# A change to a kernel

A Trainium2 kernel in raw Bass. Each change is traced through the code before it is run; then its result is given, and at the end why.

## The inputs

From the reference program:

~~~python
kernel_name = 'mk_adaln_d4_jaxref_r8_b0ee57'
~~~

The reference program's inputs, by name, type and shape:

~~~text
L0_attn_x: float32 [2, 1024, 128]
L0_attn_in_proj_w: float32 [4, 384, 128]
L0_attn_in_proj_b: float32 [4, 384]
L0_attn_out_proj_w: float32 [4, 128, 128]
L0_attn_out_proj_b: float32 [4, 128]
L0_attn_ffn1_w: float32 [4, 512, 128]
L0_attn_ffn1_b: float32 [4, 512]
L0_attn_ffn2_w: float32 [4, 128, 512]
L0_attn_ffn2_b: float32 [4, 128]
L0_attn_ln1_w: float32 [4, 128]
L0_attn_ln1_b: float32 [4, 128]
L0_attn_ln2_w: float32 [4, 128]
L0_attn_ln2_b: float32 [4, 128]
L0_attn_final_w: float32 [128]
L0_attn_final_b: float32 [128]
L0_ffn_gate_w: float32 [16, 128]
L0_ffn_expert_w: float32 [16, 128, 128]
L0_ffn_expert_b: float32 [16, 128]
L0_c: float32 [2, 128]
L0_wmod: float32 [128, 768]
L1_attn_Wq: float32 [128, 128]
L1_attn_bq: float32 [128]
L1_attn_Wk: float32 [128, 128]
L1_attn_bk: float32 [128]
L1_attn_Wv: float32 [128, 128]
L1_attn_bv: float32 [128]
L1_attn_Wo: float32 [128, 128]
L1_attn_bo: float32 [128]
L1_attn_nrope_freq: float32 [1]
L1_ffn_router_w: float32 [8, 128]
L1_ffn_router_bias: float32 [8]
L1_ffn_sw1: float32 [128, 256]
L1_ffn_sw3: float32 [128, 256]
L1_ffn_sw2: float32 [256, 128]
L1_ffn_ew1: float32 [8, 128, 128]
L1_ffn_ew2: float32 [8, 128, 128]
L1_c: float32 [2, 128]
L1_wmod: float32 [128, 768]
L2_attn_diff: float32 [4, 128, 128]
L2_attn_h_in_proj_w: float32 [512, 128]
L2_attn_h_conv_w: float32 [256, 4]
L2_attn_h_conv_b: float32 [256]
L2_attn_h_x_proj_w: float32 [40, 256]
L2_attn_h_dt_proj_w: float32 [256, 8]
L2_attn_h_dt_proj_b: float32 [256]
L2_attn_h_A_log: float32 [256, 16]
L2_attn_h_D_param: float32 [256]
L2_attn_h_out_proj_w: float32 [128, 256]
L2_attn_d_in_proj_w: float32 [512, 128]
L2_attn_d_conv_w: float32 [256, 4]
L2_attn_d_conv_b: float32 [256]
L2_attn_d_x_proj_w: float32 [40, 256]
L2_attn_d_dt_proj_w: float32 [256, 8]
L2_attn_d_dt_proj_b: float32 [256]
L2_attn_d_A_log: float32 [256, 16]
L2_attn_d_D_param: float32 [256]
L2_attn_d_out_proj_w: float32 [128, 256]
L2_ffn_gate_w: float32 [8, 128]
L2_ffn_gate_b: float32 [8]
L2_ffn_w1: float32 [8, 128, 128]
L2_ffn_b1: float32 [8, 128]
L2_ffn_w2: float32 [8, 128, 128]
L2_ffn_b2: float32 [8, 128]
L2_ffn_w3: float32 [8, 128, 128]
L2_ffn_b3: float32 [8, 128]
L2_c: float32 [2, 128]
L2_wmod: float32 [128, 768]
L3_attn_Wq: float32 [128, 128]
L3_attn_bq: float32 [128]
L3_attn_Wk: float32 [128, 128]
L3_attn_bk: float32 [128]
L3_attn_Wv: float32 [128, 128]
L3_attn_bv: float32 [128]
L3_attn_Wo: float32 [128, 128]
L3_attn_bo: float32 [128]
L3_ffn_router_w1: float32 [128, 128]
L3_ffn_router_w2: float32 [128, 16]
L3_ffn_w1: float32 [16, 128, 256]
L3_ffn_w2: float32 [16, 128, 256]
L3_ffn_w3: float32 [16, 256, 128]
L3_c: float32 [2, 128]
L3_wmod: float32 [128, 768]
~~~

## The kernel

This version passes the check below. Parts that the changes do not touch are left out, as marked.

~~~python
from contextlib import ExitStack, contextmanager
import numpy as np
import concourse.bass as bass
from concourse import mybir
F32 = mybir.dt.float32
BF16 = mybir.dt.bfloat16
U32 = mybir.dt.uint32
ALU = mybir.AluOpType
ACT = mybir.ActivationFunctionType
AX_X = mybir.AxisListType.X
P = 128
B, T = 2, 1024
N = B * T
CH = 512
NCH = N // CH
NBLK = N // P
HEADS, DH = 16, 8
NEG = -1.0e30
LN_EPS = 1e-5
PAIR_ROWS = 9 * DH
BIAS_ROWS = 6
MAX_ROWS = 3
S1_ROWS = PAIR_ROWS + BIAS_ROWS
S2_ROWS = S1_ROWS + MAX_ROWS
GROUP = 4
NGRP = HEADS // GROUP
QB = T // P
STACKS = 3
TURN_LAG = 6
FIRST_AHEAD = 10
PROB_STEPS = 3
L3_PROB_STEPS = 4
PV_LAG = 2
LAYERS = 4
HALF_SLOTS = (4, 3)
LEAD_FROM, LEAD_TO = 0.6, 1.12
# ... lines 37 to 42 stand in the diff
                  ("bq", 1), ("bk", 1), ("bo", 1), ("b1", 4), ("b2", 1),
                  ("ln1w", 1), ("ln1b", 1), ("ln2w", 1), ("ln2b", 1)):
    L0_COLS[_name] = (_at, _at + _w)
    _at += _w
L0_WIDTH = _at
_used = {}
def sbuf(nc, name, shape, dt=F32):
    n = _used[name] = _used.get(name, 0) + 1
    return nc.sbuf_tensor(f"sb_{name}_{n}", shape, dt)
@contextmanager
def phase(nc, *names):
    with ExitStack() as ctx:
        sems = [ctx.enter_context(nc.semaphore(n)) for n in names]
        with nc.Block(no_gpsimd_drain=True) as block:
            yield (block, *sems)
        numbers = sorted(s.num for s in sems)
        cuts = [i for i in range(1, len(numbers)) if numbers[i] != numbers[i - 1] + 1]
        for a, b in zip([0, *cuts], [*cuts, len(numbers)]):
            nc.all_engine_barrier(sems_to_clear=range(numbers[a], numbers[b - 1] + 1))
def chunk(t, c):
    return t[:, c * CH:(c + 1) * CH]
def wide(ap, n):
    return ap.unsqueeze(len(ap.shape)).to_broadcast([*ap.shape, n])
class Memory:
    pass
def setup(nc, M, D, ctx):
    def sb(name, shape, dt=F32):
        return ctx.enter_context(sbuf(nc, name, shape, dt))
    M.x = sb("x_T", [P, N])
    M.h = sb("h_T", [P, N])
    M.mean = sb("mean_weights", [P, P])
    M.ident = sb("ident", [P, P])
    M.ones = sb("ones_weights", [P, P])
    M.identb = sb("ident_bf16", [P, P], BF16)
    M.mask_kq = sb("mask_kq", [P, P], BF16)
    M.mask_row = sb("mask_row", [P, T])
    M.eps = sb("eps", [P, 1])
    M.mod = sb("mod", [P, 4, 6, B])
    M.ps = ctx.enter_context(nc.psum_tensor("ps", [P, 8, CH], F32))
    with ExitStack() as tmp:
        wmod = tmp.enter_context(sbuf(nc, "wmod", [P, 4, 6 * P], F32))
        cT = tmp.enter_context(sbuf(nc, "c_T", [P, 4, B], F32))
        cs = tmp.enter_context(sbuf(nc, "silu_c", [P, 4, B], F32))
        sg = tmp.enter_context(sbuf(nc, "gate_sign", [P, 4, B], F32))
        ab = tmp.enter_context(sbuf(nc, "gate_abs", [P, 4, B], F32))
        with phase(nc, "loaded", "zeroed", "consts", "silu_ready", "mod_ps", "mod_sb", "gates") as (
                block, loaded, zeroed, consts, silu_ready, mod_ps, mod_sb, gates):
            @block.sync
            def _(sp):
                sp.dma_start(cT[:], D["c_T"].rearrange("p (l b) -> p l b", b=B)).then_inc(loaded, 16)
                sp.dma_start(wmod[:], D["wmod"].rearrange("p (l n) -> p l n", l=4)).then_inc(loaded, 16)
                sp.dma_start(M.x[:], D["x_T"]).then_inc(loaded, 16)
                sp.wait_ge(loaded, 48)
            @block.gpsimd
            def _(pool):
                pool.memset(M.mean[:], 1.0 / P).then_inc(consts, 1)
                pool.memset(M.eps[:], LN_EPS).then_inc(consts, 1)
                pool.memset(M.ones[:], 1.0).then_inc(consts, 1)
                for t in (M.ident, M.identb, M.mask_kq, M.mask_row):
                    pool.memset(t[:], 0.0).then_inc(zeroed, 1)
                pool.wait_ge(zeroed, 4)
                for t in (M.ident, M.identb):
                    pool.affine_select(out=t[:], in_=t[:], compare_op=ALU.not_equal, fill=1.0, base=0,
                                       pattern=[[-1, P]], channel_multiplier=1).then_inc(consts, 1)
                pool.affine_select(out=M.mask_row[:, T - P:T], in_=M.mask_row[:, T - P:T], compare_op=ALU.is_ge, fill=NEG,
                                   base=0, pattern=[[-1, P]], channel_multiplier=1).then_inc(consts, 1)
                pool.affine_select(out=M.mask_kq[:], in_=M.mask_kq[:], compare_op=ALU.is_ge, fill=NEG, base=0,
                                   pattern=[[1, P]], channel_multiplier=-1).then_inc(consts, 1)
                pool.wait_ge(consts, 7)
            @block.scalar
            def _(act):
                act.wait_ge(loaded, 48)
                act.activation(cs[:], cT[:], ACT.Silu).then_inc(silu_ready, 1)
            @block.tensor
            def _(pe):
                pe.wait_ge(loaded, 48)
                pe.wait_ge(silu_ready, 1)
                for layer in range(4):
                    for part in range(6):
                        at = (layer * 6 + part) * B
# ... lines 123 to 229 left out
class Attention:
    def __init__(self, nc, D, ctx):
# ... lines 232 to 242 left out
        self.loads.append((self.pick[:].rearrange("p g r -> p (g r)"), D["pick_sums"]))
# ... lines 244 to 352 left out
def attention_core(nc, M, A, q_aux):
# ... lines 354 to 366 left out
    first_items.append((NG - 1, None))
    reads_before = [sum(u is not None for _, u in first_items[:k]) for k in range(len(first_items) + 1)]
    slots, at = [], 0
    for n, u in first_items:
        width = 1 if u is not None and u % QB < 4 else 2
        slots.append((at % S1_BANKS, width))
# ... lines 373 to 376 left out
    earlier = []
    for k in range(len(first_items)):
# ... lines 379 to 386 left out
        earlier.append(need)
# ... lines 388 to 399 left out
    with ExitStack() as tmp:
# ... lines 401 to 407 left out
        with phase(nc, *names, "cleared", "first_ready", "first_read", "max_split", "turn_ready", "turn_read",
# ... lines 409 to 437 left out
            def _(pe):
                def first(k):
                    n, u = first_items[k]
                    if "read" in earlier[k]:
                        pe.wait_ge(first_read, earlier[k]["read"])
                    if "turn" in earlier[k]:
                        pe.wait_ge(turn_read, earlier[k]["turn"])
# ... lines 445 to 475 left out
                def weigh(n, t):
                    half, kb = STEPS[t]
                    b, g = groups[n]
                    pe.wait_ge(exp_done, GROUP * (NST * n + t + 1))
                    if kb == 0:
                        if n or half:
                            pe.wait_ge(o_saved, 2 * n + half)
                        else:
                            pe.wait_ge(cleared, 1)
                    a = max(kb * P - half * CH, 0)
                    for j in range(GROUP):
                        mm = pe.matmul(M.ps[32 * j:32 * j + DH + 1, O_BANK, a:CH],
                                       A.v[:, b * QB + kb, GROUP * g + j, :],
                                       prob[:, (NST * n + t) % L3_PROB_STEPS, j, a:CH],
                                       start=kb == 0, stop=kb == 4 * half + 3)
                    mm.then_inc(pv_done, 1)
                k = 0
                while k < HEAD:
                    first(k)
                    k += 1
                for st in range(NG * NST):
                    for j in range(GROUP):
                        second(st // NST, st % NST, j)
                        while k < issued[GROUP * st + j]:
                            first(k)
                            k += 1
                    if st >= PV_LAG:
                        weigh((st - PV_LAG) // NST, (st - PV_LAG) % NST)
                while k < len(first_items):
                    first(k)
                    k += 1
                for st in range(NG * NST - PV_LAG, NG * NST):
                    weigh(st // NST, st % NST)
# ... lines 509 to 649 left out
class Plan:
    S1_NS, DVE_FIX, PV_SWITCH = 0.42, 70, 200
    def __init__(self, layers):
# ... lines 653 to 655 left out
        self.NT = len(self.tasks)
        self.kbs = [4 * half + 4 for _, _, half, _ in self.tasks]
        self.slot, self.use = [], []
        seen = [0, 0]
        for _, _, half, _ in self.tasks:
            self.slot.append(seen[half] % HALF_SLOTS[half])
            self.use.append(seen[half] // HALF_SLOTS[half])
# ... lines 663 to 671 left out
    def lay_first(self):
        self.first = [(tau, *piece) for tau in range(self.NT) for piece in self.pieces(tau)]
        self.task_first, self.task_end, at = [], [], 0
        for tau in range(self.NT):
            self.task_first.append(at)
            at += len(self.pieces(tau))
            self.task_end.append(at)
        cost = [hi - lo + self.DVE_FIX for _, _, _, lo, hi in self.first]
        self.reach = [0]
        for c in cost:
            self.reach.append(self.reach[-1] + c)
        self.group_cost = self.reach[-1] / (self.NT / 2)
# ... lines 684 to 697 left out
    def lay_steps(self):
# ... lines 699 to 722 left out
        def take(q, end):
# ... lines 724 to 739 left out
            if at[q] < len(items[q]):
                ready[q] = end + items[q][at[q]][1]
            return name, q, norm_of.get(q)
        self.steps = []
        now = 0.0
        def add(task=None, t=None, units=(), first=(0, 0), cost=0.0):
# ... lines 746 to 752 left out
            self.steps.append(dict(task=task, t=t, units=list(units), first=first, side=side, end=now))
        while any(at[q] < len(items[q]) for q in (0, 1)):
            add(cost=0.3)
        steps = [(tau, t) for tau in range(self.NT) for t in range(self.kbs[tau])]
        weight = []
        for tau, t in steps:
            units, width = self.units_of(tau, t)
            weight.append(sum(len(u) * width + self.DVE_FIX for u in units))
        per_group = sum(weight) / (self.NT / 2)
        def target(p):
# ... lines 763 to 765 left out
            while self.reach[k] > want + 1e-6:
# ... lines 767 to 770 left out
        def due_turns(k):
            nonlocal turned
            out = []
            while turned < self.NT and (k >= self.task_end[turned] + TURN_LAG or k == len(self.first)):
                out.append(("turn", turned))
                turned += 1
            return out
        head = target(0.0)
        while k < head:
            lo, hi = k, min(k + HEAD_BATCH, head)
            k = hi
            add(units=[("turn", x[1], None, hi) for x in due_turns(k)], first=(lo, hi),
                cost=sum(self.reach[i + 1] - self.reach[i] for i in range(lo, hi)) / 960)
        done = 0.0
        for st, (tau, t) in enumerate(steps):
            units, width = self.units_of(tau, t)
            lo, rows = k, []
            for u in units:
                done += (len(u) * width + self.DVE_FIX) / per_group
                k = target(done)
                rows.append(("exp", tau, u, k))
                rows += [("turn", x[1], None, k) for x in due_turns(k)]
            mask = 0.06 * GROUP if width < CH or t == 4 * self.tasks[tau][2] else 0.0
            cost = 4 * width * 0.42e-3 + mask + 4 * width * 0.42e-3 + 0.2 + sum(
                self.first[i][4] - self.first[i][3] for i in range(lo, k)) * 0.42e-3
            add(tau, t, rows, (lo, k), cost)
            if t == self.kbs[tau] - 1 and tau % NGRP == NGRP - 1:
                ready[tau // NGRP + 4] = now + O_TIMES[5]
        while any(at[q] < len(items[q]) for q in range(NQ)):
            add(cost=0.3)
        assert k == len(self.first) and turned == self.NT
        self.count()
    def count(self):
        self.unit_exp_end, self.turn_unit, self.task_last_unit, self.step_of = {}, {}, {}, {}
        self.side_index, self.side_of, self.turn_step, first_step = {}, {}, {}, {}
        self.step_index, self.norm_end, self.second_norm = {}, {}, {}
        self.part_of, part_step, side_step = {}, {}, {}
        st = v = m = 0
        for s, step in enumerate(self.steps):
            step["units_at"] = v
            lo, hi = step["first"]
            for kind, tau, heads, _ in step["units"]:
                if kind == "turn":
                    self.turn_unit[tau], self.turn_step[tau] = v, s
                else:
                    self.task_last_unit[tau] = v
                    self.unit_exp_end[(tau, step["t"])] = v
                v += 1
            for k in range(lo, hi):
                first_step[k] = s
            if step["task"] is not None:
                self.step_index[(step["task"], step["t"])] = st
                self.step_of[(step["task"], step["t"])] = s
                self.last_core = s
                st += 1
            step["side_after"] = (len(step["units"]) - 1) // 2
            step["side_first"] = hi
            if step["task"] is not None:
                step["side_first"] = min(step["units"][step["side_after"]][3] + 2, hi)
            if step["side"]:
                name, q, n = step["side"]
                step["m"] = m
                side_step[(name, q)] = s
                if name == "mean":
                    self.second_norm[n] = q >= 4 and (name, q) not in self.side_of
                if name != "down0":
                    self.side_index[step["side"]] = m
                    self.side_of[(name, q)] = m
                    m += 1
                if name in ("up3", "v"):
                    self.norm_end[n] = m
                if name in ("q", "k"):
                    self.part_of[(name, q)] = len(self.part_of)
                    part_step[(name, q)] = s
        self.v_side = {q: i for (name, q), i in self.side_of.items() if name == "v"}
        self.splits, total, self.split_at = [], 0, {}
        for tau in range(self.NT):
            total += 4
            self.splits.append(total)
            self.split_at.setdefault(first_step[self.task_end[tau] - 1], []).append(tau)
        def later(s, us):
            s0 = s
# ... lines 853 to 858 stand in the diff
        for tau in range(self.NT):
            l, b, half, g = self.tasks[tau]
            duty.setdefault(self.turn_step[tau] + 1, []).append((0, "rows", tau))
            saved = self.last_core
            if tau + 1 < self.NT:
                saved = self.step_of[(tau + 1, 1)]
                self.saves.setdefault(saved, []).append(tau)
            duty.setdefault(saved + 1, []).append((1, "out", tau))
            if g == NGRP - 1:
                c = tau // NGRP
                duty.setdefault(later(saved, O_TIMES[0]), []).append((2, "heads", c))
                self.recip_at.setdefault(later(saved, O_TIMES[1]), []).append(c)
                duty.setdefault(later(saved, O_TIMES[2]), []).append((2, "recips", c))
                duty.setdefault(later(saved, O_TIMES[3]), []).append((2, "spread", c))
                self.norm_at.setdefault(later(saved, O_TIMES[4]), []).append(c)
            q = tau // NGRP
            s = max(part_step[("q", q)], part_step[("k", q)]) + 3
            if self.use[tau]:
# ... lines 877 to 882 stand in the diff
        for l in range(1, self.layers):
            s = side_step[("down1", 4 * (l - 1) + 3)] + 1 if l >= 2 else 0
            duty.setdefault(s, []).append((5, "weights", l))
        self.duties = [sorted(duty.get(s, []), key=lambda x: x[0]) for s in range(max(duty) + 1)]
def decoder(nc, M, D, W, alibi):
    plan = Plan(LAYERS)
    steps, tasks = plan.steps, plan.tasks
    S2_BANK, RING, O_BANK, SIDE = 3, 3, 6, 7
    ROWS = 4 * GROUP
    def col(l, name):
        a, b = L0_COLS[name]
        return W[:, l % 2, a:b]
    with ExitStack() as tmp:
        def sb(name, shape, dt=F32):
            return tmp.enter_context(sbuf(nc, name, shape, dt))
        va = sb("v_first_half", [P, 2, B, 4, HEADS, DH + 1])
        vb = sb("v_second_half", [P, B, 4, HEADS, DH + 1])
        qst = [sb(f"q_stack_half{h}", [S2_ROWS, HALF_SLOTS[h], GROUP, CH], BF16) for h in range(2)]
        kst = [sb(f"k_stack_half{h}", [S2_ROWS, HALF_SLOTS[h], h + 1, GROUP, CH], BF16) for h in range(2)]
        prob = sb("prob", [P, PROB_STEPS, GROUP, CH])
        junk = sb("masked_scores", [P, 3, CH], BF16)
        rowmax = sb("row_max", [P, 3, 2, ROWS])
        mrest = sb("max_rest", [P, ROWS])
        m3 = sb("max_parts", [P, 2, 3, ROWS], BF16)
        turned = sb("max_rows", [3 * ROWS, 2, P], BF16)
        o_raw = sb("o_raw", [P, 2, CH])
        o_all = sb("o_heads", [P, 2, CH])
        o_sum = sb("o_sums", [P, 2, CH])
        sums = sb("sum_blocks", [P, 2, CH // 8])
        sqr = sb("ln_squares", [P, 2, CH])
        var_ = sb("ln_variance", [P, 2, 4])
        rstd = sb("ln_rstd", [P, 2, 4])
        power = sb("ln_power", [P, 4])
        hid = sb("ffn_hidden", [P, 4, CH])
        full = sb("qk_full", [P, 2, CH])
        parts = sb("qk_parts", [P, 2, 3, CH], BF16)
        def z(q):
            at = (q % 4) * CH
            return M.x[:, at:at + CH]
        def h_of(n):
            return M.h[:, (n % 2) * CH:(n % 2 + 1) * CH]
        def cen(n):
            return M.h[:, (2 + n % 2) * CH:(3 + n % 2) * CH]
        def v_of(l, b, kb):
            return va[:, l % 2, b, kb] if kb < 4 else vb[:, b, kb - 4]
        def place(tau, t):
            half = tasks[tau][2]
            a = max(t * P - half * CH, 0)
            return a, CH - a, t >= 4 * half
        names = ([f"stack{h}_in{s}" for h in range(2) for s in range(HALF_SLOTS[h])]
                 + [f"rows{h}_in{s}" for h in range(2) for s in range(HALF_SLOTS[h])])
        with phase(nc, *names, "cleared", "ones_set", "first_ready", "first_done", "max_split", "s2_ready", "unit_done",
                   "pv_done", "o_saved", "o_out0", "o_out1", "o_in0", "o_in1", "recip_ready", "recip_out0", "recip_out1",
                   "recip_in0", "recip_in1", "o_normed", "side_ready", "side_free",
                   "squared", "rstd_ready", "normed", "gelu_done", "hi_ready", "rest_ready", "mid_ready", "lo_ready",
                   "parts_out0", "parts_out1", "weights_in", "aux_in") as (block, *sems):
            n0 = HALF_SLOTS[0]
            stack_in = (sems[:n0], sems[n0:n0 + HALF_SLOTS[1]])
            sems = sems[sum(HALF_SLOTS):]
            rows_in = (sems[:n0], sems[n0:n0 + HALF_SLOTS[1]])
            (cleared, ones_set, first_ready, first_done, max_split, s2_ready, unit_done, pv_done, o_saved, o_out0,
             o_out1, o_in0, o_in1, recip_ready, recip_out0, recip_out1, recip_in0, recip_in1, o_normed, side_ready, side_free, squared, rstd_ready, normed, gelu_done, hi_ready,
             rest_ready, mid_ready, lo_ready, parts_out0, parts_out1, weights_in, aux_in) = sems[sum(HALF_SLOTS):]
            o_out, o_in, parts_out = (o_out0, o_out1), (o_in0, o_in1), (parts_out0, parts_out1)
            recip_out, recip_in = (recip_out0, recip_out1), (recip_in0, recip_in1)
            @block.sync
            def _(sp):
                def max_rows(tau):
                    l, b, half, g = tasks[tau]
                    s = plan.slot[tau]
                    sp.wait_ge(unit_done, plan.turn_unit[tau] + 1)
                    for part in range(3):
                        row = S1_ROWS + part
                        sp.dma_start(qst[half][row:row + 1, s, :, :].rearrange("o j (i q) -> o (j i) q", i=4),
                                     turned[ROWS * part:ROWS * (part + 1), tau % 2, :]).then_inc(rows_in[half][s], 16)
                def o_rows(tau):
                    c, g = divmod(tau, NGRP)
                    p = c % 2
                    sp.wait_ge(o_saved, tau + 1)
                    if c >= 2 and g == 0:
# ... lines 963 to 1037 left out
            def _(pe):
                def first(k):
# ... lines 1040 to 1042 left out
                    if k == plan.task_first[tau]:
# ... lines 1044 to 1058 left out
                    if t == 0 and heads[0] == 0:
                        pe.wait_ge(rows_in[half][s], 48 * (plan.use[tau] + 1))
                    if v >= RING:
                        pe.wait_ge(unit_done, v - RING + 1)
                    a, w, diag = place(tau, t)
                    n = len(heads)
                    bank = M.ps[:, S2_BANK + v % RING, 0:n * w]
                    if n > 1:
                        pe.matmul(bank.rearrange("p (j q) -> p j q", j=n)[:, :, 0:P], M.identb[:],
                                  M.mask_kq[:].unsqueeze(1).to_broadcast([P, n, P]), start=True, stop=False)
                    for x, j in enumerate(heads):
                        for lo in range(0, w, P if n > 1 else w):
                            hi = lo + (P if n > 1 else w)
                            mm = pe.matmul(bank[:, x * w + lo:x * w + hi],
                                           kst[half][0:S2_ROWS, s, t // 4, j, t % 4 * P:(t % 4 + 1) * P],
                                           qst[half][0:S2_ROWS, s, j, a + lo:a + hi], start=n == 1,
                                           stop=x == n - 1 and hi == w and (n > 1 or not diag))
                    if n == 1 and diag:
                        mm = pe.matmul(bank[:, 0:P], M.identb[:], M.mask_kq[:], start=False, stop=True)
                    mm.then_inc(s2_ready, 1)
                def weigh(tau, t):
                    l, b, half, g = tasks[tau]
                    st = plan.step_index[(tau, t)]
                    pe.wait_ge(unit_done, plan.unit_exp_end[(tau, t)] + 1)
                    if t == 0:
                        pe.wait_ge(side_free, plan.v_side[tau // NGRP] + 1)
                        if tau:
                            pe.wait_ge(o_saved, tau)
                        else:
                            pe.wait_ge(cleared, 1)
                            pe.wait_ge(ones_set, 3)
                    a, w, diag = place(tau, t)
                    for j in range(GROUP):
                        mm = pe.matmul(M.ps[32 * j:32 * j + DH + 1, O_BANK, a:CH], v_of(l, b, t)[:, GROUP * g + j, :],
                                       prob[:, st % PROB_STEPS, j, a:CH], start=t == 0, stop=t == plan.kbs[tau] - 1)
                    mm.then_inc(pv_done, 1)
                def side(name, q, n, m):
                    l = q // 4
                    out = M.ps[:, SIDE, :]
                    pe.wait_ge(side_free, m)
                    if name == "proj":
                        pe.wait_ge(o_normed, q - 3)
                        pe.matmul(out, col(l - 1, "wo"), o_all[:, q % 2, :], start=True, stop=True).then_inc(side_ready, 1)
                    elif name == "mean":
                        pe.matmul(out, M.mean[:], z(q), start=True, stop=True).then_inc(side_ready, 1)
                    elif name == "var":
                        pe.wait_ge(squared, n + 1)
                        for blk in range(4):
                            mm = pe.matmul(out[:, blk:blk + 1], sqr[:, n % 2, blk * P:(blk + 1) * P], M.mean[:, 0:1],
                                           start=True, stop=True)
                        mm.then_inc(side_ready, 1)
                    elif name == "bcast":
                        pe.wait_ge(rstd_ready, n + 1)
                        for blk in range(4):
                            mm = pe.matmul(out[:, blk * P:(blk + 1) * P],
                                           rstd[:, n % 2, blk:blk + 1].to_broadcast([P, P]), M.ident[:],
                                           start=True, stop=True)
                        mm.then_inc(side_ready, 1)
                    elif name[:2] == "up":
                        f = int(name[2])
                        pe.wait_ge(normed, n + 1)
                        pe.matmul(out, col(l - 1, "w1")[:, f * P:(f + 1) * P], h_of(n), start=True,
                                  stop=True).then_inc(side_ready, 1)
                    elif name == "down0":
                        pe.wait_ge(gelu_done, q - 3)
                        for f in range(2):
                            pe.matmul(out, col(l - 1, "w2")[:, f * P:(f + 1) * P], hid[:, f, :], start=f == 0, stop=False)
                    elif name == "down1":
                        for f in range(2, 4):
                            mm = pe.matmul(out, col(l - 1, "w2")[:, f * P:(f + 1) * P], hid[:, f, :], start=False,
                                           stop=f == 3)
                        mm.then_inc(side_ready, 1)
                    else:
                        if l:
                            pe.wait_ge(weights_in, 16 * l)
                        pe.wait_ge(normed, n + 1)
                        if name == "v":
                            for blk in range(4):
                                mm = pe.matmul(out[:, blk * P:(blk + 1) * P], h_of(n)[:, blk * P:(blk + 1) * P],
                                               col(l, "wv"), start=True, stop=True)
# ... lines 1139 to 1145 stand in the diff
                    for x, (kind, tau, heads, upto) in enumerate(units):
                        if kind == "turn":
                            turn(step["units_at"] + x, tau)
                        else:
                            second(step["units_at"] + x, tau, step["t"], heads)
                        while k < upto and step["task"] is not None:
                            first(k)
                            k += 1
                        if step["side"] and step["task"] is not None and x == step["side_after"]:
                            side(*step["side"], step["m"])
                    if step["task"] is None and step["side"]:
                        side(*step["side"], step["m"])
                    while k < last:
# ... lines 1159 to 1169 stand in the diff
                    tau, j, i, lo, hi = plan.first[k]
                    half = tasks[tau][2]
                    at = j * 4 + i - 4 * half
                    w = hi - lo
                    dve.wait_ge(first_ready, k + 1)
                    if k == plan.task_first[tau] and tau >= 3:
                        dve.wait_ge(max_split, plan.splits[tau - 3])
                    if hi < (i + 1) * P:
                        dve.reduce_max(rowmax[:, tau % 3, 0, at:at + 1], M.ps[:, k % RING, 0:w],
                                       AX_X).then_inc(first_done, 1)
                    else:
                        start, seen = -3.0e38, k - 2
                        if lo:
                            start = rowmax[:, tau % 3, 0, at:at + 1]
                            seen = max(seen, plan.piece_at[(tau, j, i, 0)] + 1)
                        if seen > 0:
                            dve.wait_ge(first_done, seen)
                        dve.tensor_tensor_reduce(
                            out=junk[:, k % 3, 0:w], in0=M.ps[:, k % RING, 0:w], in1=M.mask_row[:, T - w:T], scale=1.0,
                            scalar=start, op0=ALU.add, op1=ALU.max,
                            accum_out=rowmax[:, tau % 3, 1, at:at + 1]).then_inc(first_done, 1)
                def side(name, q, n, m):
                    l = q // 4
                    ps = M.ps[:, SIDE, :]
                    dve.wait_ge(side_ready, m + 1)
                    if name == "proj":
                        dve.scalar_tensor_tensor(z(q), ps, col(l - 1, "bo"), z(q), ALU.add, ALU.add).then_inc(side_free, 1)
                    elif name == "mean":
                        dve.tensor_tensor(cen(n), z(q), ps, ALU.subtract).then_inc(side_free, 1)
                    elif name == "var":
                        dve.tensor_scalar(var_[:, n % 2, :], ps[:, 0:4], LN_EPS, None, ALU.add).then_inc(side_free, 1)
                    elif name == "bcast":
                        dve.tensor_tensor(sqr[:, n % 2, :], cen(n), ps, ALU.mult).then_inc(side_free, 1)
                    elif name[:2] == "up":
                        f = int(name[2])
                        dve.tensor_scalar(hid[:, f, :], ps, col(l - 1, "b1")[:, f:f + 1], None,
                                          ALU.add).then_inc(side_free, 1)
                    elif name == "down1":
                        dve.scalar_tensor_tensor(z(q), ps, col(l - 1, "b2"), z(q), ALU.add, ALU.add).then_inc(side_free, 1)
                    elif name == "v":
                        v = va[:, l % 2, q // 2 % 2] if q % 2 == 0 else vb[:, q // 2 % 2]
                        dve.tensor_tensor(v[:, :, :, 0:DH], ps.rearrange("p (k h d) -> p k h d", k=4, h=HEADS),
                                          col(l, "bv").rearrange("p (h d) -> p h d", h=HEADS).unsqueeze(1)
                                          .to_broadcast([P, 4, HEADS, DH]), ALU.add).then_inc(side_free, 1)
                    else:
                        u = plan.part_of[(name, q)]
                        if u >= 2:
                            dve.wait_ge(lo_ready, u - 1)
                        dve.tensor_scalar(full[:, u % 2, :], ps, col(l, "b" + name), DH ** -0.5 if name == "q" else 1.0,
                                          ALU.add, ALU.mult).then_inc(side_free, 1)
                def recip(c):
                    dve.wait_ge(o_in[c % 2], 32 * (c // 2 + 1))
                    dve.reciprocal(sums[:, c % 2, :], sums[:, c % 2, :]).then_inc(recip_ready, 1)
                dve.memset(M.ps[:, O_BANK, :], 0.0).then_inc(cleared, 1)
                for s, step in enumerate(steps):
                    k, last = step["first"]
                    while k < step["side_first"]:
                        first(k)
                        k += 1
                    if step["side"] and step["side"][0] != "down0":
                        side(*step["side"], step["m"])
                    while k < last:
                        first(k)
                        k += 1
                    for x in plan.recip_at.get(s, ()):
                        recip(x)
            @block.scalar
            def _(act):
                def turn(v, tau):
                    act.wait_ge(s2_ready, v + 1)
                    if tau >= 2:
                        half = tasks[tau - 2][2]
                        act.wait_ge(rows_in[half][plan.slot[tau - 2]], 48 * (plan.use[tau - 2] + 1))
                    act.activation(turned[:, tau % 2, :], M.ps[0:3 * ROWS, S2_BANK + v % RING, 0:P],
                                   ACT.Copy).then_inc(unit_done, 1)
                def weight(v, tau, t, heads):
                    st = plan.step_index[(tau, t)]
                    a, w, diag = place(tau, t)
                    act.wait_ge(s2_ready, v + 1)
                    if heads[0] == 0 and st >= PROB_STEPS:
# ... lines 1250 to 1253 left out
                def save(tau):
                    act.wait_ge(pv_done, plan.step_index[(tau, plan.kbs[tau] - 1)] + 1)
# ... lines 1256 to 1289 left out
                for s, step in enumerate(steps):
# ... lines 1291 to 1298 left out
                    if s == plan.last_core:
                        save(plan.NT - 1)
# ... lines 1301 to 1309 left out
            def _(pool):
# ... lines 1311 to 1349 left out
                for s, step in enumerate(steps):
# ... lines 1351 to 1385 left out
def steps(eng, sem):
# ... lines 1387 to 1400 left out
def route(nc, M, G, E, kind, router, bias=None):
    with ExitStack() as tmp:
# ... lines 1403 to 1417 left out
        with phase(nc, "made", "logits_ready", "shifted", "exped", "chain", "gates_ready",
# ... lines 1419 to 1460 left out
            def _(dve):
                done = steps(dve, chain)
# ... lines 1463 to 1780 left out
def attn_l1(nc, M, D):
# ... lines 1782 to 1784 left out
    with ExitStack() as ctx:
# ... lines 1786 to 1799 left out
        with ExitStack() as tmp:
# ... lines 1801 to 1806 left out
            with phase(nc, "weights_in", "positions_made", "cleared", "base_ready", "log_ready", "root_ready",
# ... lines 1808 to 1815 left out
                def _(pool):
# ... lines 1817 to 1819 left out
                    done = steps(pool, cleared)
# ... lines 1821 to 1838 left out
                def _(dve):
                    done = steps(dve, chain)
# ... lines 1841 to 1908 left out
        with ExitStack() as tmp:
# ... lines 1910 to 1915 left out
            with phase(nc, "s1_ready", "piece_max", "max_joined", "max_turned", "chain", "max_rows_in") as (
# ... lines 1917 to 1930 left out
                def _(dve):
                    done = steps(dve, chain)
# ... lines 1933 to 1953 left out
        with ExitStack() as tmp:
            prob = tmp.enter_context(sbuf(nc, "prob", [P, 3, CH]))
            rec = tmp.enter_context(sbuf(nc, "sum_recip", [DH1, 2, CH]))
            with phase(nc, "s2_ready", "exp_done", "pv_done", "recip_ready", "normed") as (
                    block, s2_ready, exp_done, pv_done, recip_ready, normed):
                @block.tensor
                def _(pe):
                    def weigh(u):
                        s, kb = units[u]
                        b, h = pairs[sets[s][0]]
                        pe.wait_ge(exp_done, u + 1)
                        if kb == 0 and s >= 2:
                            pe.wait_ge(normed, s - 1)
                        pe.matmul(M.ps[:, 4 + s % 2, :], v[:, b * QB + kb, h, :], prob[:, u % 3, :],
                                  start=kb == 0, stop=kb == QB - 1).then_inc(pv_done, 1)
                    for u, (s, kb) in enumerate(units):
# ... lines 1970 to 1977 left out
                        if u:
                            weigh(u - 1)
                    weigh(len(units) - 1)
# ... lines 1981 to 2023 left out
def mamba(nc, M, D):
    seqs = [(d, b) for d in range(DI) for b in range(B)]
    PAD = TAPS - 1
    with ExitStack() as ctx:
# ... lines 2028 to 2095 left out
        with ExitStack() as tmp:
# ... lines 2097 to 2106 left out
            with phase(nc, "dbl_ready", "dbl_copied", "step_ready", "chain", "biased", "abs_done", "exp_done", "plus",
# ... lines 2108 to 2157 left out
                def _(dve):
                    done = steps(dve, chain)
# ... lines 2160 to 2311 left out
def moe_l3(nc, M, D, X=None):
    E, F, CAP = 16, 2, 32
# ... lines 2314 to 2317 left out
    with ExitStack() as ctx:
# ... lines 2319 to 2331 left out
        with ExitStack() as tmp:
# ... lines 2333 to 2344 left out
            with phase(nc, "loaded", "made", "r1_ready", "r1_done", "logits_ready", "max_ready", "exped", "chain",
# ... lines 2346 to 2404 left out
                def _(dve):
                    done = steps(dve, chain)
# ... lines 2407 to 2440 left out
        with ExitStack() as tmp:
# ... lines 2442 to 2447 left out
            NT = B * CAP
            GE = CH // (F * NT)
            with phase(nc, "hot_ready", "gathered", "xsel_ready", "gate_ready", "value_ready", "silu_ready",
# ... lines 2451 to 2454 left out
                def _(pe):
# ... lines 2456 to 2461 left out
                    def down(g):
# ... lines 2463 to 2465 left out
                        for k in range(GE):
                            for f in range(F):
                                at = (k * F + f) * NT
                                mm = pe.matmul(M.ps[:, 6 + g % 2, k * NT:(k + 1) * NT], X.down[:, g * GE + k, f, :],
                                               hid[:, g % 2, at:at + NT], start=f == 0, stop=f == F - 1)
                        mm.then_inc(down_ready, 1)
                    for g in range(E // GE):
                        for which, ready in ((0, gate_ready), (1, value_ready)):
                            if g >= 2:
                                pe.wait_ge(silu_ready if which == 0 else hidden_ready, g - 1)
                            for k in range(GE):
                                for f in range(F):
                                    at = (k * F + f) * NT
                                    mm = pe.matmul(M.ps[:, 2 + 2 * which + g % 2, at:at + NT],
# ... lines 2480 to 2497 left out
                def _(dve):
# ... lines 2499 to 2504 left out
                    for g in range(E // GE):
# ... lines 2506 to 2512 left out
                        for b in range(B):
                            es = slice(g * GE * CAP, (g + 1) * GE * CAP)
                            src = M.ps[:, 6 + g % 2, 0:GE * NT].rearrange("p (e b s) -> p b e s", b=B, s=CAP)[:, b]
# ... lines 2516 to 2624 left out
def layout(i):
# ... lines 2626 to 2632 left out
    for l in range(4):
        w, b = i["L0_attn_in_proj_w"][l], i["L0_attn_in_proj_b"][l]
        v = lambda n: i["L0_attn_" + n][l][:, None]
        layers.append(np.concatenate([
# ... lines 2637 to 2704 left out
~~~

## The check

Each version is built for the chip and then run in the instruction-level simulator with its race detector on. The run must end, and the outputs must be finite and agree with the reference within bounds. A version can fail by a data race, a semaphore race, a deadlock, NaN or inf, wrong values, a read of memory that it has not written, or a refusal by the build. The simulator fills memory that was never written with NaN and refuses most reads of bytes that still belong to an earlier tile.

## Change 1, to the kernel above

~~~diff
--- before.py
+++ after.py
@@ -37,6 +37,7 @@
 HEAD_BATCH = 4
 O_TIMES = (8.0, 14.0, 15.0, 20.0, 30.0, 34.0)
 STACK_DMAS = 5
+STACK_AHEAD = 16.0
 L0_COLS = {}
 _at = 0
 for _name, _w in (("wq", P), ("wk", P), ("wv", P), ("bv", P), ("wo", P), ("w1", 4 * P), ("w2", 4 * P),
@@ -853,6 +854,11 @@
             while s < len(self.steps) - 1 and (self.steps[s]["end"] < self.steps[s0]["end"] + us or s == s0):
                 s += 1
             return s
+        def earlier(s, us):
+            s0 = s
+            while s and self.steps[s0]["end"] - self.steps[s - 1]["end"] < us:
+                s -= 1
+            return s
         self.piece_at = {(tau, j, i, lo): k for k, (tau, j, i, lo, hi) in enumerate(self.first)}
         self.saves, self.norm_at, self.recip_at, self.prior, latest = {}, {}, {}, {}, {}
         duty = {}
@@ -877,6 +883,7 @@
                 self.prior[tau] = latest[(half, self.slot[tau])]
                 s = max(s, self.step_of[(self.prior[tau], self.kbs[self.prior[tau]] - 1)] + 1)
             latest[(half, self.slot[tau])] = tau
+            s = max(s, earlier(first_step[self.task_first[tau]], STACK_AHEAD))
             duty.setdefault(s, []).append((4, "stack", tau))
         for x, s in part_step.items():
             duty.setdefault(s + 2, []).append((3, "part", x))
@@ -1139,7 +1146,7 @@
                             mm.then_inc(side_ready, 1)
                         else:
                             pe.matmul(out, col(l, "w" + name), h_of(n), start=True, stop=True).then_inc(side_ready, 1)
-                behind = None
+                behind = []
                 for step in steps:
                     k, last = step["first"]
                     units = step["units"]
@@ -1159,11 +1166,14 @@
                         first(k)
                         k += 1
                     if step["task"] is not None:
-                        if behind:
-                            weigh(*behind)
-                        behind = (step["task"], step["t"])
-                        if behind == (plan.NT - 1, plan.kbs[-1] - 1):
-                            weigh(*behind)
+                        if len(behind) == 2:
+                            for task, t in behind:
+                                weigh(task, t)
+                            behind = []
+                        behind.append((step["task"], step["t"]))
+                        if behind[-1] == (plan.NT - 1, plan.kbs[-1] - 1):
+                            for task, t in behind:
+                                weigh(task, t)
             @block.vector
             def _(dve):
                 def first(k):
~~~

### Trace

**Step 1. Hunks in order.**
- Hunk 1 adds the constant `STACK_AHEAD = 16.0`.
- Hunk 2 adds `earlier(s, us)` inside `Plan.count`. It reads `self.steps[...]["end"]`.
- Hunk 3 raises the duty step of `(4, "stack", tau)` by a `max` with `earlier(first_step[self.task_first[tau]], STACK_AHEAD)`. It concerns the order of DMA duties that fill `qst`/`kst`, and the semaphores `stack_in`.
- Hunk 4 makes `behind` a list in the tensor block of `decoder`.
- Hunk 5 issues `weigh` in pairs. It touches PSUM bank 6 (`O_BANK`), `prob` (3 slots), `pv_done`, and the waits on `unit_done`, `o_saved` and `side_free`.

**Step 2. Are the names in hunks 2 and 3 defined?** `first_step` is filled by `for k in range(lo, hi): first_step[k] = s`, and `assert k == len(self.first)` shows that every k is covered, so `first_step[self.task_first[tau]]` exists. `end` is stored by `add`. `earlier` is defined before the task loop and stops at s = 0 through `while s and`. The function of that name in `attention_core` is a list in another scope. The plan builds.

**Step 3. Where does a stack duty land?** Let s0 be the step of the task's first score piece. The loop moves back while `end[s0] - end[s-1] < 16`. A wide core step is costed at 4·512·0.42e-3 twice plus 0.2, about 1.9 us, with first pieces and mask on top. Sixteen microseconds is therefore several steps. For the first tasks the older value of s stands. The new bound never exceeds s0.

**Step 4. Can the later duty close a cycle?** The tensor engine's `first` for the task needs the stack, so no duty ahead of it may need tensor work at or beyond s0. `rows` stands at `turn_step + 1` and waits for a turn of the step before. `out` stands at `saved + 1` and waits for a save of the step before. `recips` may share a step with its `recip`, which the vector engine issues after that step's pieces. With the new bound deciding, that step is several before s0 and needs no piece of this task. Where the old expression decides, the duty has not moved. The duties ahead of a moved stack can all be met.

**Step 5. Do the stacks of one slot keep their order and their counts?** For a reused slot, s is at least the last core step of `self.prior[tau]` plus one, and the prior's own new bound is at or before its first pieces, which precede its last core step. A slot's loads stay in task order. The `max` only raises s, so the reuse guard is kept. The number of DMAs is the same, so `stack_in` totals do not change.

**Step 6. Could the source of the stack be overwritten during the delay?** The loads follow the `part` duties by step, and parts of the next layer exist too. For the same chunk the next layer's projection needs `o_normed`, hence all its tasks. A key chunk of the first half is also read by second-half tasks of that batch, which may load later. Whether the source is separate per layer is in left-out lines. This remains a small open risk, not a finding.

**Step 7. Which weighs fall in which step?** Core steps are numbered st.
- st 0: the list is empty, append 0.
- st 1: length 1, append 1.
- st 2: length 2, weigh 0 and 1, then append 2.
- st 3: append 3.
- st 4: weigh 2 and 3, append 4.

At every even st from 2, the weighs st-2 and st-1 go out after the step's units. `kbs` is 4 or 8, both even, so every task starts on an even st and a pair never spans two tasks.

**Step 8. Does the three-slot `prob` ring deadlock?** The activation side guards at `heads[0] == 0 and st >= PROB_STEPS`; its wait line is left out, but slot st % 3 needs weigh st-3, that is `pv_done` ≥ st-2.
- st 3 needs 1. Weighs 0 and 1 were issued in step 2.
- st 4 needs 2, which is present before step 4 begins.
- st 5 needs 3. Step 4 issues weighs 2 and 3.
- st 6 needs 4, present since step 4.

For even st, the count before the step is exactly st-2, with no slack but enough. For odd st it is st-1. While the tensor engine runs `second` in step st it waits for `unit_done` of v-3, a unit of step st or earlier, so no exp of step st+1 is needed before the weighs.

**Step 9. Could a side matmul block ahead of the weighs?** In even step st a side may wait for activation work such as `gelu_done`. Activation work up to step st needs only weighs up to st-3, all issued. A cycle would need the side to wait for activation work of step st+1, although sides are spaced by `ready` times after the earlier stage. The printed plan places no side before its producer's step.

**Step 10. Does the save handshake still turn?** Take a task with last core index L, which is odd. Its final weigh goes out at st L+1, which is `(tau + 1, 0)`, as before the change. `save(tau)` is placed in step `(tau + 1, 1)` and waits for `pv_done` ≥ L+1, already issued. `weigh(tau+1, 0)` now goes out in step `(tau + 1, 2)` and waits for `o_saved` ≥ tau+1, produced one step before. Bank 6 is thus read by the save between the last `stop` and the next `start`. The four outputs start at partitions 0, 32, 64 and 96, so their `start` clears fall in separate quadrants, as the Trainium skill's PSUM page describes the zero region.

**Step 11. Is the tail complete?** The total of core steps is even, so the last index is odd. In the step before it the list was flushed and holds one entry. In the last step the length is 1, the entry is appended, `behind[-1]` matches, and both are weighed in order. `save(plan.NT - 1)` at `last_core` finds its count. No weigh is lost or doubled.

**Step 12. Are the values read by a later weigh still there?** `va` alternates by `l % 2`. `vb` is single: its rewrite for q+4 follows `proj`, which waits for `o_normed` of the same second-half chunk, the only reader of that `vb[:, b]`. Its weighs are complete by then. The wait for `side_free` at t = 0 only becomes easier. That closes the overwrite.

**Step 13. Weighing.** No certain fault appears. The riskiest new access is the delayed read of `prob` slots. It is closed by `if heads[0] == 0 and st >= PROB_STEPS` with the pair issued in each even step, and by even `kbs`. What is left is the unseen source buffer of the stacks. The forecast is that the version passes.

Verdict before the run: it passes the check (chance of passing: 80 in 100).

### Result

The version passed the check. It also gave the right result on a Trainium2 chip.

## Why change 1 passed

A near version deadlocked:

~~~text
DeadlockException: Deadlock detected!
simulate(): machine quiescent with 23 timeline(s) still parked — deadlock:
  core 0 I-11813: parked on SemWait { wait: SyncWait { sync_type: semaphore, id: 149, ant_name: Some("o_normed"), wait_mode: sem_ge_imm, wait_value: Some(16), wait_reg: None }, receive_overhead_ns: 29 }
  core 0 I-16537: parked on SemWait { wait: SyncWait { sync_type: semaphore, id: 143, ant_name: Some("o_in1"), wait_mode: sem_ge_imm, wait_value: Some(256), wait_reg: None }, receive_overhead_ns: 7 }
[cut]
~~~

From that version to this one:

~~~diff
--- before.py
+++ after.py
@@ -1172,6 +1172,7 @@
                             behind = []
                         behind.append((step["task"], step["t"]))
-                for task, t in behind:
-                    weigh(task, t)
+                        if behind[-1] == (plan.NT - 1, plan.kbs[-1] - 1):
+                            for task, t in behind:
+                                weigh(task, t)
             @block.vector
             def _(dve):
~~~

The easiest place to break is the tail of the paired weighs. `kbs` is 4 or 8, so the number of core steps is even: the last even step flushes the list and keeps one entry, and the last core step adds the second. No later core step flushes them. Under `if behind[-1] == (plan.NT - 1, plan.kbs[-1] - 1):` both are issued in that last core step.

The near version issued them after the loop over `steps`. Steps without a task still follow, and their sides run inside that loop. Side "proj" waits `pe.wait_ge(o_normed, q - 3)`, which is 16 at q = 19. That needs `save(plan.NT - 1)`, whose `pv_done` count needs the weighs queued behind the wait. The message fits: I-11813 is parked on `o_normed` at 16, likely this projection. I-16537 is parked on `o_in1` at 256, the value that `recip(15)` waits for, since 32 * (15 // 2 + 1) = 256. The rule, that a wait may not stand ahead of its own producer on one in-order queue, follows from the code, and the message shows the result.

Elsewhere the pairs fit the three `prob` slots. Before an even step st, st-2 weighs are issued, just the number that reusing the slot of st-3 requires. The activation wait itself is left out.

The trace in hindsight. Steps 7, 8, 10 and 11 decided it, and their counts recompute: flushes at even st, st-2 weighs before an even step and st-1 before an odd one. Step 11 places the final pair in the last core step and ties it to `save(plan.NT - 1)`, but does not name the later "proj" wait for `o_normed` that makes this placement necessary. Step 9 rested on left-out lines of `take`, step 8 partly on the unseen activation wait, step 6 on unseen stack sources, and step 4 on a duty loop that is not printed. The passing run, with its race detector on, and the right result on the chip settle those doubts for this version only.

To carry over. When matmuls are batched behind a loop, check that the leftover batch is issued before any later wait on the same engine that depends on it, including waits in the steps after the last core step, and that the batch fits the buffer ring.
